# Attention window schedule re-timed (row maxima, negation, head masking, output fills) and the final fetches given one semaphore per batch

A Trainium2 kernel in raw Bass, reviewed for correctness before it was run.

## The reference

~~~python
import numpy as np
import jax
import jax.numpy as jnp
def _softmax(x, axis=-1):
    return jax.nn.softmax(x, axis=axis)
def _gelu(x):
    return jax.nn.gelu(x, approximate=True)
def _silu(x):
    return jax.nn.silu(x)
def _sigmoid(x):
    return jax.nn.sigmoid(x)
def _layernorm(x, axis=-1, eps=1e-05):
    m = jnp.mean(x, axis=axis, keepdims=True)
    v = jnp.var(x, axis=axis, keepdims=True)
    return (x - m) / jnp.sqrt(v + eps)
def _scatter_add(tgt, idx, src, axis=0):
    return tgt.at[idx].add(src)
def _segment_sum(src, seg, n):
    return jax.ops.segment_sum(src, seg, n)
kernel_name = 'mk_recurrent_d1_jaxref_r8_5b6736'
def setup_inputs(seed: int=0):
    np.random.seed(seed)
    _w = jnp.asarray
    def _L0_attn_setup():
        import jax, jax.numpy as jnp
        import numpy as np
        N_HEAD = 16
        PAGE_SIZE = 32
        ROPE_THETA = 10000.0
        def _rope_tables(T, D, dtype):
            inv = 1.0 / ROPE_THETA ** (np.arange(0, D, 2, dtype=np.float32) / D)
            ang = np.outer(np.arange(T, dtype=np.float32), inv)
            return (jnp.asarray(np.cos(ang), dtype), jnp.asarray(np.sin(ang), dtype))
        def _apply_rope(x, cos, sin):
            x1 = x[..., 0::2]
            x2 = x[..., 1::2]
            c = cos[None, :, None, :]
            s = sin[None, :, None, :]
            out = jnp.stack([x1 * c - x2 * s, x1 * s + x2 * c], axis=-1)
            return out.reshape(x.shape)
        key = jax.random.key(seed)
        ks = jax.random.split(key, 6)
        B, T, E = (2, 256, 128)
        L = E // 2
        sc = lambda fan: 1.0 / np.sqrt(fan)
        return {'x': jax.random.normal(ks[0], (B, T, E), jnp.float32), 'wq': jax.random.normal(ks[1], (E, E), jnp.float32) * sc(E), 'w_down': jax.random.normal(ks[2], (E, L), jnp.float32) * sc(E), 'wk_up': jax.random.normal(ks[3], (L, E), jnp.float32) * sc(L), 'wv_up': jax.random.normal(ks[4], (L, E), jnp.float32) * sc(L), 'wo': jax.random.normal(ks[5], (E, E), jnp.float32) * sc(E)}
    _L0_attn_in = _L0_attn_setup()
    def _L0_ffn_setup():
        import jax, jax.numpy as jnp
        import numpy as np
        B, F, D, H, E, K = (4, 256, 128, 256, 8, 2)
        key = jax.random.key(seed)
        ks = jax.random.split(key, 9)
        sc = lambda k, shape, fan_in: jax.random.normal(k, shape, jnp.float32) * fan_in ** (-0.5)
        return {'x': jax.random.normal(ks[0], (B, F, D), jnp.float32), 'rw1': sc(ks[1], (D, D), D), 'rb1': jnp.zeros((D,), jnp.float32), 'rw2': sc(ks[2], (D, E), D), 'rb2': jnp.zeros((E,), jnp.float32), 'ew1': sc(ks[3], (E, D, H), D), 'eb1': jnp.zeros((E, H), jnp.float32), 'ew2': sc(ks[4], (E, H, D), H), 'eb2': jnp.zeros((E, D), jnp.float32)}
    _L0_ffn_in = _L0_ffn_setup()
    _d = {'L0_attn_x': _L0_attn_in['x'], 'L0_attn_wq': _L0_attn_in['wq'], 'L0_attn_w_down': _L0_attn_in['w_down'], 'L0_attn_wk_up': _L0_attn_in['wk_up'], 'L0_attn_wv_up': _L0_attn_in['wv_up'], 'L0_attn_wo': _L0_attn_in['wo'], 'L0_ffn_rw1': _L0_ffn_in['rw1'], 'L0_ffn_rb1': _L0_ffn_in['rb1'], 'L0_ffn_rw2': _L0_ffn_in['rw2'], 'L0_ffn_rb2': _L0_ffn_in['rb2'], 'L0_ffn_ew1': _L0_ffn_in['ew1'], 'L0_ffn_eb1': _L0_ffn_in['eb1'], 'L0_ffn_ew2': _L0_ffn_in['ew2'], 'L0_ffn_eb2': _L0_ffn_in['eb2']}
    _x0 = _d['L0_attn_x']
    _d['L0_attn_x'] = jax.random.normal(jax.random.fold_in(jax.random.key(seed), 1), (8, 512, 128), dtype=_x0.dtype)
    del _x0
    return _d
def reference(L0_attn_x, L0_attn_wq, L0_attn_w_down, L0_attn_wk_up, L0_attn_wv_up, L0_attn_wo, L0_ffn_rw1, L0_ffn_rb1, L0_ffn_rw2, L0_ffn_rb2, L0_ffn_ew1, L0_ffn_eb1, L0_ffn_ew2, L0_ffn_eb2):
    def _L0_attn_ref(x, wq, w_down, wk_up, wv_up, wo):
        import jax, jax.numpy as jnp
        import numpy as np
        N_HEAD = 16
        PAGE_SIZE = 32
        ROPE_THETA = 10000.0
        def _rope_tables(T, D, dtype):
            inv = 1.0 / ROPE_THETA ** (np.arange(0, D, 2, dtype=np.float32) / D)
            ang = np.outer(np.arange(T, dtype=np.float32), inv)
            return (jnp.asarray(np.cos(ang), dtype), jnp.asarray(np.sin(ang), dtype))
        def _apply_rope(x, cos, sin):
            x1 = x[..., 0::2]
            x2 = x[..., 1::2]
            c = cos[None, :, None, :]
            s = sin[None, :, None, :]
            out = jnp.stack([x1 * c - x2 * s, x1 * s + x2 * c], axis=-1)
            return out.reshape(x.shape)
        B, T, E = x.shape
        H = N_HEAD
        D = E // H
        q = (x @ wq).reshape(B, T, H, D)
        lat = x @ w_down
        k = (lat @ wk_up).reshape(B, T, H, D)
        v = (lat @ wv_up).reshape(B, T, H, D)
        cos, sin = _rope_tables(T, D, x.dtype)
        q = _apply_rope(q, cos, sin)
        k = _apply_rope(k, cos, sin)
        scale = 1.0 / jnp.sqrt(jnp.asarray(D, x.dtype))
        scores = jnp.einsum('bqhd,bkhd->bhqk', q, k) * scale
        pages = jnp.arange(T) // PAGE_SIZE
        allowed = pages[None, :] <= pages[:, None]
        scores = jnp.where(allowed[None, None], scores, jnp.finfo(scores.dtype).min)
        attn = jax.nn.softmax(scores, axis=-1)
        out = jnp.einsum('bhqk,bkhd->bqhd', attn, v).reshape(B, T, E)
        return out @ wo
    def _L0_ffn_ref(x, rw1, rb1, rw2, rb2, ew1, eb1, ew2, eb2):
        import jax, jax.numpy as jnp
        import numpy as np
        B, F, D, H, E, K = (4, 256, 128, 256, 8, 2)
        b, f, d = x.shape
        t = x.reshape(b * f, d)
        logits = jax.nn.silu(t @ rw1 + rb1) @ rw2 + rb2
        vals, idx = jax.lax.top_k(logits, K)
        rows = jnp.arange(t.shape[0])[:, None]
        masked = jnp.full_like(logits, -jnp.inf).at[rows, idx].set(vals)
        w = jax.nn.softmax(masked, axis=1)
        eh = jax.nn.silu(jnp.einsum('td,edh->teh', t, ew1) + eb1[None])
        eo = jnp.einsum('teh,ehd->ted', eh, ew2) + eb2[None]
        y = t + jnp.einsum('te,ted->td', w, eo)
        return y.reshape(b, f, d)
    x = L0_attn_x
    xn = _layernorm(x, axis=-1)
    s = _L0_attn_ref(xn, L0_attn_wq, L0_attn_w_down, L0_attn_wk_up, L0_attn_wv_up, L0_attn_wo)
    g = _silu(_L0_ffn_ref(xn, L0_ffn_rw1, L0_ffn_rb1, L0_ffn_rw2, L0_ffn_rb2, L0_ffn_ew1, L0_ffn_eb1, L0_ffn_ew2, L0_ffn_eb2))
    x = x + s * g
    return x
_drawn_inputs = setup_inputs
def setup_inputs(seed=0):
    import zlib
    import numpy as np
    out = dict(_drawn_inputs(seed))
    spreads = {'L0_ffn_rb1': (0.0, 0.65),
     'L0_ffn_rb2': (0.0, 0.52),
     'L0_ffn_eb1': (0.0, 0.8),
     'L0_ffn_eb2': (0.0, 0.8)}
    factors = {}
    for name, (base, spread) in spreads.items():
        noise = np.random.default_rng([zlib.crc32(name.encode()), seed]).standard_normal(out[name].shape)
        drawn = base * np.exp(spread * noise) if base else spread * noise
        out[name] = jnp.asarray(drawn.astype(out[name].dtype))
    for name, factor in factors.items():
        out[name] = (out[name] * factor).astype(out[name].dtype)
    return out
~~~

## The kernel before

This version failed with a semaphore race:

~~~text
SemaphoreRace: DVE (I-6857) waits for semaphore $175 fetched >= 16, which can be met by SP (I-1110) (incremented it to 16) and also by SP (I-1128) (incremented it to 112): on hardware the wait may pass after either.
~~~

Parts that the change does not touch are left out, as marked.

~~~python
from contextlib import ExitStack
import numpy as np
import concourse.bass as bass
from concourse import mybir
F32 = mybir.dt.float32
F32R = mybir.dt.float32r
I32 = mybir.dt.int32
ALU = mybir.AluOpType
ACT = mybir.ActivationFunctionType
AX = mybir.AxisListType.X
P = 128
B, T, E = 8, 512, 128
H, D = 16, 8
L = E // 2
PAGE = 32
NE, HID = 8, 256
TT = T // P
NG = 4
GH = H // NG
HALVES = HID // P
NL1 = NE * HALVES
NSTEP = NG * 3
NEXP = NSTEP * 2
MAXIMA = ((0, (0, 1, 2, 3)), (1, (0, 1, 2, 3)), (2, (0, 1)), (2, (2, 3)), (3, (0, 1)), (3, (2, 3)))
NM = len(MAXIMA)
NMAX = NG * NM
SCALE = float(np.float32(1.0) / np.sqrt(np.float32(D)))
BIG = float(2.0 ** 100)
EPS = 1e-5
MASK0, MAX0 = 96, 96 + 3 * TT
MAX_SLOT = 8
NTOP = 11
NBANK = 6
BT = B * TT
ROWS = 256
NTILE = (2 * B * T + NE * (ROWS - 1)) // ROWS
MAX_FILL = B * T // ROWS
BURST = 4
W_RING = 2 * BURST
NBURST = -(-NTILE // BURST)
WPACK = HID + HALVES * E + E + HALVES
B2, B1 = HID + HALVES * E, HID + HALVES * E + E
ZERO = GH * T * 2
DVE_GROUPS = (0, 1)
def tiles_of(burst):
    return range(BURST * burst, min(NTILE, BURST * burst + BURST))
def maximum(G, m):
    return [("max", G // NG, NM * (G % NG) + m)] if G < NG * B else []
def opening():
    seq = [("prep", 0, 0), ("stats", 0, 0), ("norm", 0, 0), ("x_cols", 0, 0), ("proj", 0, 0), ("proj", 0, 1),
           ("split", 0, 0), ("split", 0, 1)]
    seq += [("stack", 0, g) for g in range(NG)]
    seq += [("consts", 0, 0), ("router", 0, 0), ("stats", 1, 0)] + [("norm", b, 0) for b in range(1, B)]
    seq += [("x_cols", 1, 0), ("values", 0, 0), ("logits", 0, 0), ("heads", 0, 0)]
    for b in range(1, B):
        seq += ([("x_cols", b + 1, 0)] if b + 1 < B else []) + [("router", b, 0)] + maximum(0, b - 1)[:b <= NM]
        seq += [("logits", b, 0)]
    seq += [("exp_table", 0, 0), ("negate", 0, 0), ("heads", 0, 1), ("neg_max", 0, 0)]
    return seq + [m for k in range(4) for m in maximum(1, k)]
def fills(b, g):
    late, nxt = b >= 1, b + 1 < B
    seq = [[], [], []]
    if g == 0:
        seq[0] += [("values", b, 0)] if late else []
        seq[0] += [("heads", b, 2)]
        seq[0] += [("x_cols", b + 1, 1)] if nxt else []
        seq[1] += [("proj", b + 1, 0)] if nxt else []
        seq[2] += [("proj", b + 1, 1), ("split", b + 1, 0)] if nxt else []
    elif g == 1:
        seq[0] += [("heads", b, 3)]
        seq[0] += [("split", b + 1, 1), ("stack", b + 1, 0)] if nxt else []
        seq[1] += [("out_rows", b - 1, 0)] if late else []
        seq[2] += [("out_rows", b - 1, 1)] if late else []
    elif g == 2:
        seq[0] += [("heads", b + 1, 0)] if nxt else []
        seq[0] += [("stack", b + 1, 1)] if nxt else []
        seq[1] += [("out_cols", b - 1, 0)] if late else []
        seq[2] += [("project", b - 1, 0)] if late else []
    else:
        seq[0] += [("heads", b + 1, 1)] if nxt else []
        seq[0] += [("stack", b + 1, 2)] if nxt else []
    if g == 0 and late:
        seq[0] += [("stack", b, 3)]
    return seq
ROUTE = [("top", 0, n) for n in range(NTOP)] + [("gap", 0, 0), ("count", 0, 0), ("ranks", 0, 0), ("places", 0, 0),
                                                 ("scatter", 0, 0), ("weights", 0, 0)]
FIRST_BURST = 9
GATHER_FROM = FIRST_BURST + NBURST + 1
COMBINE_FROM = GATHER_FROM + 3
def window(b, g, route):
    w = NG * b + g
    nb, ng = (w + 1) // NG, (w + 1) % NG
    ahead = [maximum(w + 1, 4) + maximum(w + 1, 5), maximum(w + 2, 0) + maximum(w + 2, 1),
             maximum(w + 2, 2) + maximum(w + 2, 3)]
    burst = w - FIRST_BURST
    run = 0 <= burst < NBURST
    seq = []
    if burst == -1:
        seq += [("load", i, k) for i in (0, 1) for k in tiles_of(i)]
    if GATHER_FROM <= w < GATHER_FROM + B:
        seq.append(("gather", w - GATHER_FROM, 0))
    for k, fill in enumerate(fills(b, g)):
        n = 3 * g + k
        if k == 2 and run:
            seq.append(("slots_in", burst, 0))
        seq += [("scores", b, 2 * n)] + ahead[k][0:1] + [("scores", b, 2 * n + 1)] + ahead[k][1:2]
        if k == 0 and nb < B:
            seq.append(("negate", nb, ng))
        if k == 1 and nb < B:
            seq.append(("neg_max", nb, ng))
        if n >= 1:
            seq.append(("pv", b, n - 1))
        elif b >= 1:
            seq.append(("pv", b - 1, NSTEP - 1))
        seq += fill
        for _ in range(4):
            if route:
                seq.append(route.pop(0))
    if run:
        seq += [("silu_table", burst, 0), ("layer1", burst, 0), ("layer1", burst, 1), ("layer2", burst, 0),
                ("layer2", burst, 1), ("exp_table", burst + 1, 0), ("store_rows", burst, 0)]
        if burst + 2 < NBURST:
            seq += [("load", burst + 2, k) for k in tiles_of(burst + 2)]
    if 0 <= w - COMBINE_FROM < B:
        seq.append(("combine", w - COMBINE_FROM, 0))
    if b == B - 1 and g >= 2:
        seq += [("fetch", c, 0) for c in range(3 * g - 6, 3 * g - 3)]
    return seq
def program():
    seq, route = opening(), list(ROUTE)
    for b in range(B):
        for g in range(NG):
            seq += window(b, g, route)
    last = B - 1
    seq += [("combine", c, 0) for c in range(max(0, NG * B - COMBINE_FROM), B)]
    seq += [("end_table", 0, 0), ("fetch", B - 2, 0), ("pv", last, NSTEP - 1), ("gate", 0, 0), ("gate", 1, 0),
            ("out_rows", last, 0), ("out_rows", last, 1), ("gate", 2, 0), ("gate", 3, 0), ("result", 0, 0),
            ("out_cols", last, 0), ("gate", 4, 0), ("gate", 5, 0), ("result", 1, 0), ("result", 2, 0),
            ("project", last, 0), ("gate", 6, 0), ("gate", 7, 0), ("fetch", last, 0)]
    return seq + [("result", b, 0) for b in range(3, B)]
STEPS = program()
BANKS = {"x_cols": 1, "proj": 2, "values": 1, "router": 1, "logits": 1, "max": 2, "scores": 2, "neg_max": 1, "out_rows": 2,
         "out_cols": 1, "project": 1, "ranks": 2, "slots_in": 2, "layer1": 2, "layer2": 2}
JOBS = [s for s in STEPS if s[0] in BANKS]
JOB_AT = {s: j for j, s in enumerate(JOBS)}
def counts():
    seen, count = {}, {}
    for s in STEPS:
        assert s not in count, s
        seen[s[0]] = count[s] = seen.get(s[0], 0) + 1
    return count
def placement():
    at, holder, place, freed = 0, [None] * NBANK, {}, {}
    for s in JOBS:
# ... lines 155 to 159 left out
        at = (at + n) % NBANK
    return place, freed
COUNT = counts()
PLACE, FREED = placement()
def build(nc, x, wq, w_down, wk_up, wv_up, wo, rw1, rb1, rw2, rb2, ew1, eb1, ew2, eb2,
          cos_t, sin_t, ident_c, key_rows, query_rows, head_mask, rank_c, out):
    ctx = ExitStack()
    with ctx:
        def sb(name, shape, dt=F32):
            return ctx.enter_context(nc.sbuf_tensor(name, shape, dt))
        def sem(name):
            return ctx.enter_context(nc.semaphore(name))
        def dram(name, shape):
            return nc.dram_tensor(name, shape, F32).ap()
# ... lines 174 to 210 left out
        row_max = sb("row_max", [P, NG, TT, GH])
        neg_max = sb("neg_max", [P, NG, TT, MAX_SLOT])
        v_cols = sb("v_cols", [P, TT, H, 32])
        probs = sb("probs", [P, 2, GH, T])
# ... lines 215 to 221 left out
        w_ring = area[:, 0:W_RING * WPACK].rearrange("p (k w) -> p k w", k=W_RING)
        s_all = x_all
        slots = area[:, W_RING * WPACK:].rearrange("p (k a d) -> p k a d", k=W_RING, a=2)
        work = sb("work", [P, BURST * (HALVES * ROWS + ROWS)])
# ... lines 226 to 243 left out
        slot_rows = dram("slot_rows", (NTILE * ROWS, E))
        y_rows = dram("y_rows", (NTILE * ROWS, E))
        s_rows = dram("s_rows", (B, P, TT * E))
        ring = ctx.enter_context(nc.psum_tensor("ring", [P, NBANK, T], F32))
        wide = [ctx.enter_context(nc.psum_tensor(f"wide{i}", [P, T], F32)) for i in range(2)]
        s_x0, s_x, s_att_w, s_kv_w, s_const, s_table, s_rw, s_pack, zeroed = (
            sem(n) for n in ("s_x0", "s_x", "s_att_w", "s_kv_w", "s_const", "s_table", "s_rw", "s_pack", "zeroed"))
        prep_dve, prep_pe, prep_act, prep_pool = sem("prep_dve"), sem("prep_pe"), sem("prep_act"), sem("prep_pool")
        var_ready, rstd_ready, xn_ready = sem("var_ready"), sem("rstd_ready"), sem("xn_ready")
        shift_ready = sem("shift_ready")
        x_col_ready, rope_ready, roped_ready = sem("x_col_ready"), sem("rope_ready"), sem("roped_ready")
        hi_ready, lo_ready = sem("hi_ready"), sem("lo_ready")
        q_in = [sem(f"q_in{g}") for g in range(NG)]
        k_in = [sem(f"k_in{g}") for g in range(NG)]
        neg_in = [sem(f"neg_in{g}") for g in range(NG)]
        heads_ready = [sem(f"heads_ready{g}") for g in range(NG)]
        slot_full, max_done, exp_done = sem("slot_full"), sem("max_done"), sem("exp_done")
        neg_ready, neg_rows_ready = sem("neg_ready"), sem("neg_rows_ready")
        pv_done, o_done, v_ready = sem("pv_done"), sem("o_done"), sem("v_ready")
        rows_ready, o_t_ready, s_ready, s_stored = sem("rows_ready"), sem("o_t_ready"), sem("s_ready"), sem("s_stored")
        r_ready, logits_read, gap_ready, tanh_ready = (
            sem("r_ready"), sem("logits_read"), sem("gap_ready"), sem("tanh_ready"))
        counted, ranks_read, place_ready, tiles_ready, weights_ready = (
            sem("counted"), sem("ranks_read"), sem("place_ready"), sem("tiles_ready"), sem("weights_ready"))
        scattered = sem("scattered")
        w_in_ring = [sem(f"w_in_ring{k}") for k in range(W_RING)]
        slots_ready, hidden_ready, y_ready, y_stored = (
            sem("slots_ready"), sem("hidden_ready"), sem("y_ready"), sem("y_stored"))
        pairs_in = [sem(f"pairs_in{k}") for k in range(2)]
        mixed, fetched, x_again, gated, stored = (
            sem("mixed"), sem("fetched"), sem("x_again"), sem("gated"), sem("stored"))
        result_ready = sem("result_ready")
        dve_step, pool_step, act_step = sem("dve_step"), sem("pool_step"), sem("act_step")
        done_of = {"x_cols": x_col_ready, "proj": rope_ready, "values": v_ready, "router": r_ready, "logits": logits_read,
                   "max": max_done, "scores": exp_done, "neg_max": neg_rows_ready, "out_rows": rows_ready,
                   "out_cols": o_t_ready, "project": s_ready, "ranks": ranks_read, "slots_in": slots_ready,
                   "layer1": hidden_ready, "layer2": y_ready}
        def take(pe, step):
            for prev in FREED[step]:
                pe.wait_ge(done_of[prev[0]], COUNT[prev])
            return ring[:, PLACE[step], :]
        def wait_full(eng, step):
            eng.wait_ge(slot_full, JOB_AT[step] + 1)
            return ring[:, PLACE[step], :]
        def run(do):
            for kind, b, n in STEPS:
                if kind in do:
                    do[kind](b, n)
        def halves_of(burst, q):
            return [k % BURST for k in tiles_of(burst) if k % BURST // 2 == q]
        block = ctx.enter_context(nc.Block())
        @block.sync
        def _(sp):
            tokens = x.rearrange("b (t p) e -> p b t e", p=P)
            tiles = x_all.rearrange("p (b t) e -> p b t e", b=B)
            sp.dma_start(tiles[:, 0], tokens[:, 0]).then_inc(s_x0, 16)
            sp.dma_start(ident[:], ident_c).then_inc(s_att_w, 16)
            sp.dma_start(w_in[:, 0, :], wq).then_inc(s_att_w, 16)
            sp.dma_start(w_in[:, 1, 0:L], w_down).then_inc(s_kv_w, 16)
            sp.dma_start(kv_up[:, 0:E], wk_up).then_inc(s_kv_w, 16)
# ... lines 304 to 310 left out
            for t in range(TT):
                sp.dma_start(tiles[:, 1:B, t, :], tokens[:, 1:B, t]).then_inc(s_x, 16)
            sp.dma_start(rank[:], rank_c.partition_broadcast(P)).then_inc(s_rw, 16)
            sp.dma_start(rb2_bc[:], rb2.partition_broadcast(P)).then_inc(s_rw, 16)
# ... lines 315 to 317 left out
            sp.dma_start(rb1_col[:], rb1.unsqueeze(1), allow_slow_non_contiguous=True).then_inc(s_rw, 16)
            def stack(b, g):
                if b >= 1:
                    sp.wait_ge(pv_done, NSTEP * (b - 1) + 3 * g + 3)
# ... lines 322 to 333 left out
            def maxima(b, g):
                sp.wait_ge(neg_rows_ready, NG * b + g + 1)
                sp.dma_start(q_stack[MAX0:MAX0 + MAX_SLOT, g, :].bitcast(F32), neg_rows[:, g, :]).then_inc(neg_in[g], 16)
            def load(burst, k):
                if k == 0:
                    sp.wait_ge(s_pack, 16 * 6)
                    sp.wait_ge(tiles_ready, 1)
                    sp.wait_ge(scattered, 16 * 2 * BT)
                if burst >= 2:
                    sp.wait_ge(y_ready, 2 * burst - 2)
                expert = sp.value_load(tile_e[0:1, k:k + 1], min_val=0, max_val=NE - 1)
                sp.dma_start(w_ring[:, k % W_RING, :],
                             w_pack[bass.ds(expert, 1)].rearrange("o p w -> (o p) w")).then_inc(w_in_ring[k % W_RING], 16)
                sp.dma_start(slots[:, k % W_RING, :, :], slot_rows[ROWS * k:ROWS * k + ROWS, :].rearrange(
                    "(a p) d -> p a d", p=P)).then_inc(w_in_ring[k % W_RING], 16)
            def store_rows(burst, _):
                sp.wait_ge(y_ready, 2 * burst + 2)
                for k in tiles_of(burst):
                    sp.dma_start(y_rows[ROWS * k:ROWS * k + ROWS, :].rearrange("(a p) d -> p a d", p=P),
                                 y_out[:, k % BURST, :, :]).then_inc(y_stored, 16)
            def project(b, _):
                sp.wait_ge(s_ready, b + 1)
                sp.dma_start(s_rows[b], s_sb[:].rearrange("p t e -> p (t e)")).then_inc(s_stored, 16)
            def fetch(b, _):
                if b == 0:
                    sp.wait_ge(y_ready, 2 * NBURST)
                    sp.wait_ge(heads_ready[NG - 1], GH * B)
                    sp.wait_ge(lo_ready, 2 * B)
                sp.wait_ge(s_stored, 16 * b + 16)
                sp.dma_start(s_all[:, TT * b:TT * b + TT, :].rearrange("p t e -> p (t e)"), s_rows[b]).then_inc(fetched, 16)
                half = rope_t[:].rearrange("p a c t -> p (a c) t") if b < NG else k_stack[:]
                sp.dma_start(half[:, b % NG, :].rearrange("p (t e) -> p t e", e=E), tokens[:, b]).then_inc(x_again, 16)
            def result(b, _):
                sp.wait_ge(result_ready, b + 1)
                sp.dma_start(out[b].rearrange("(t p) e -> p t e", p=P), s_all[:, TT * b:TT * b + TT, :]).then_inc(stored, 16)
            run({"stack": stack, "neg_max": maxima, "load": load, "store_rows": store_rows, "project": project,
                 "fetch": fetch, "result": result})
            sp.wait_ge(stored, 16 * B)
        @block.tensor
        def _(pe):
            mm, turned = nc.tensor.matmul, nc.tensor.transpose
            def prep(b, n):
                pe.wait_ge(s_att_w, 32)
                pe.wait_ge(s_kv_w, 48)
                turned(wide[0][0:L, 0:E], w_in[:, 1, 0:L], ident[:]).then_inc(prep_pe, 1)
                pe.wait_ge(prep_act, 1)
                mm(wide[0][:, 0:2 * E], wd_t, kv_up, start=True, stop=True).then_inc(prep_pe, 1)
            def x_cols(b, n):
                pe.wait_ge(xn_ready, b + 1)
                ps = take(pe, ("x_cols", b, n))
                for t in range(TT):
                    last = turned(ps[:, 0, t * P:(t + 1) * P], xn[:, TT * b + t, :], ident[:])
                last.then_inc(slot_full, 1)
            def proj(b, which):
                pe.wait_ge(x_col_ready, COUNT[("x_cols", b, 1 if b else 0)])
                if b == 0:
                    pe.wait_ge(prep_dve, 2)
                ps = take(pe, ("proj", b, which))
                for term in range(2):
                    last = mm(ps[:, term, :], w_att[:, 2 * which + term, :], x_col[:, b % 2, :], start=True, stop=True)
                last.then_inc(slot_full, 1)
            def values(b, n):
                ps = take(pe, ("values", b, n))
                for t in range(TT):
                    last = mm(ps[:, 0, t * E:(t + 1) * E], x_col[:, b % 2, t * P:(t + 1) * P], w_v[:], start=True, stop=True)
                last.then_inc(slot_full, 1)
            def router(b, n):
                pe.wait_ge(x_col_ready, COUNT[("x_cols", b, 0)])
                if b == 0:
                    pe.wait_ge(s_rw, 16 * 6)
# ... lines 404 to 417 left out
            def max_scores(b, m):
                g, (i, heads) = m // NM, MAXIMA[m % NM]
                if m % NM == 0:
                    pe.wait_ge(q_in[g], 48 * b + 48)
                    pe.wait_ge(heads_ready[g], GH * b + GH)
                ps = take(pe, ("max", b, m))
                width = max(2, i + 1) * P
                for k, r in enumerate(heads):
                    at = k * 2 * T // len(heads)
                    last = mm(ps[:, at // T, at % T:at % T + width], q_stack[0:MAX0, g, i * P:(i + 1) * P],
                              k_head[0:MAX0, GH * g + r, 0:width], start=True, stop=True)
                last.then_inc(slot_full, 1)
            def neg_max_t(b, g):
                pe.wait_ge(neg_ready, NG * b + g + 1)
                ps = take(pe, ("neg_max", b, g))
                for i in range(TT):
                    last = turned(ps[0:MAX_SLOT, 0, i * P:(i + 1) * P], neg_max[:, g, i, :], ident[:])
                last.then_inc(slot_full, 1)
            def scores(b, e):
                n, half = divmod(e, 2)
                g, j = divmod(n, 3)
                if j == 0 and half == 0:
                    pe.wait_ge(neg_in[g], 16 * b + 16)
                ps = take(pe, ("scores", b, e))
                for r in range(2):
                    h = GH * g + 2 * half + r
                    if j < 2:
                        last = mm(ps[:, r, j * P:T], k_head[:, h, j * P:(j + 1) * P], q_stack[:, g, j * P:T],
                                  start=True, stop=True)
                    else:
                        mm(ps[:, r, 0:2 * P], k_head[:, h, 3 * P:T], q_stack[:, g, 2 * P:T], start=True, stop=True)
                        last = mm(ps[:, r, 2 * P:T], k_head[:, h, 2 * P:3 * P], q_stack[:, g, 2 * P:T],
                                  start=True, stop=True)
                last.then_inc(slot_full, 1)
            def pv(b, n):
                g, j = divmod(n, 3)
                if n == 0:
                    pe.wait_ge(v_ready, b + 1)
                    if b == 0:
                        pe.wait_ge(prep_dve, 3)
                if j == 0 and NG * b + g >= 2:
                    pe.wait_ge(o_done, NG * b + g - 1)
                pe.wait_ge(exp_done, NEXP * b + 2 * n + 2)
                parts = ((j, j * P, j * P),) if j < 2 else ((2, 2 * P, 2 * P), (3, P, 3 * P))
                for tile, src, dst in parts:
                    for r in range(GH):
# ... lines 464 to 466 left out
                last.then_inc(pv_done, 1)
            def out_rows(b, half):
                if half == 0:
                    pe.wait_ge(o_done, NG * b + NG)
                ps = take(pe, ("out_rows", b, half))
                for k in range(2):
                    for g in range(NG):
                        i = 2 * half + k
                        last = turned(ps[:, k, g * P:(g + 1) * P], o_cols[:, g, i * P:(i + 1) * P], ident[:])
                last.then_inc(slot_full, 1)
            def out_cols(b, n):
                pe.wait_ge(rows_ready, 2 * b + 2)
                ps = take(pe, ("out_cols", b, n))
                for t in range(TT):
                    last = turned(ps[:, 0, t * P:(t + 1) * P], o_rows[:, t, :], ident[:])
                last.then_inc(slot_full, 1)
            def project(b, n):
                pe.wait_ge(o_t_ready, b + 1)
                ps = take(pe, ("project", b, n))
                for t in range(TT):
                    last = mm(ps[:, 0, t * E:(t + 1) * E], o_t[:, t * P:(t + 1) * P], w_in[:, 3, :], start=True, stop=True)
# ... lines 488 to 506 left out
            def layer2(burst, q):
# ... lines 508 to 514 left out
                last.then_inc(slot_full, 1)
            run({"prep": prep, "x_cols": x_cols, "proj": proj, "values": values, "router": router, "logits": logits,
                 "ranks": ranks, "max": max_scores, "neg_max": neg_max_t, "scores": scores, "pv": pv, "out_rows": out_rows,
                 "out_cols": out_cols, "project": project, "slots_in": slots_in, "layer1": layer1, "layer2": layer2})
        @block.scalar
        def _(act):
# ... lines 521 to 527 left out
            def silu_table(b, n):
                load_table(ACT.Silu)
            def exp_table(b, n):
                load_table(ACT.Exp)
            def prep(b, n):
# ... lines 533 to 550 left out
            def norm(b, n):
                if b == 0:
                    return
                act.wait_ge(shift_ready, 1)
                for t in range(TT * b, TT * b + TT):
                    last = activation(xn[:, t, :], x_all[:, t, :], ACT.Identity, scale=rstd[:, t:t + 1],
                                      bias=shift[:, t:t + 1])
                last.then_inc(xn_ready, 1)
            def x_cols(b, n):
                ps = wait_full(act, ("x_cols", b, n))
                copy(x_col[:, b % 2, :], ps[:, 0, :]).then_inc(x_col_ready, 1)
            def router(b, n):
# ... lines 563 to 569 left out
            def neg_max_t(b, g):
                ps = wait_full(act, ("neg_max", b, g))
                if b >= 1:
                    act.wait_ge(neg_in[g], 16 * b)
                elif g == 0:
                    act.wait_ge(prep_dve, 3)
                copy(neg_rows[:, g, :], ps[0:MAX_SLOT, 0, :]).then_inc(neg_rows_ready, 1)
            def heads(b, g):
                if g in DVE_GROUPS:
                    return
                act.wait_ge(k_in[g], 48 * b + 48)
                if b >= 1:
# ... lines 582 to 585 left out
            def scores(b, e):
                n, half = divmod(e, 2)
                lo = (0, P, P)[n % 3]
                if b == 0 and e == 0:
                    act.wait_ge(zeroed, 16 * -(-(NTILE * ROWS // P * E) // ZERO))
                if NSTEP * b + n >= 2:
                    act.wait_ge(pv_done, NSTEP * b + n - 1)
                ps = wait_full(act, ("scores", b, e))
                activation(probs[:, n % 2, 2 * half:2 * half + 2, lo:T], ps[:, :, lo:T], ACT.Exp,
                           scale=SCALE).then_inc(exp_done, 1)
            def out_cols(b, n):
                ps = wait_full(act, ("out_cols", b, n))
                copy(o_t[:], ps[:, 0, :]).then_inc(o_t_ready, 1)
            def project(b, n):
                ps = wait_full(act, ("project", b, n))
                if b >= 1:
                    act.wait_ge(s_stored, 16 * b)
# ... lines 603 to 614 left out
            def gate(b, n):
                act.wait_ge(mixed, b + 1)
                activation(xn[:, TT * b:TT * b + TT, :], xn[:, TT * b:TT * b + TT, :], ACT.Silu).then_inc(gated, 1)
            run({"prep": prep, "norm": norm, "consts": consts, "x_cols": x_cols, "router": router, "gap": gap, "neg_max": neg_max_t, "heads": heads,
                 "scores": scores, "out_cols": out_cols, "project": project, "silu_table": silu_table,
                 "exp_table": exp_table, "end_table": silu_table, "slots_in": slots_in, "layer1": layer1, "gate": gate})
        @block.vector
        def _(dve):
            V = nc.vector
# ... lines 624 to 650 left out
            def row_stats(first, n):
                lo, hi = (TT, BT) if first else (0, TT)
                if first:
                    dve.wait_ge(s_x, 16 * TT)
                else:
                    dve.wait_ge(s_x0, 16)
                cut = slice(lo, hi)
# ... lines 658 to 671 left out
            def norm(b, n):
                if b:
                    return
                dve.wait_ge(rstd_ready, 1)
                for t in range(TT * b, TT * b + TT):
                    ins = ts(xn[:, t, :], x_all[:, t, :], mean[:, t:t + 1], rstd[:, t:t + 1], ALU.subtract, ALU.mult)
                ins.then_inc(xn_ready, 1)
            def proj(b, which):
                ps = wait_full(dve, ("proj", b, which))
                if b == 0 and which == 0:
                    dve.wait_ge(s_table, 32)
                tt(rope_t[:, which], ps[:], turn[:], ALU.mult).then_inc(rope_ready, 1)
            def split(b, which):
                dve.wait_ge(rope_ready, 2 * b + which + 1)
                tt(roped[:, which, :], rope_t[:, which, 0, :], rope_t[:, which, 1, :],
                   ALU.add).then_inc(roped_ready, 1)
                if which == 0 and b >= 1:
                    for g in range(NG):
                        dve.wait_ge(q_in[g], 48 * b)
# ... lines 691 to 694 left out
                tt(roped_lo[:, which, :], roped[:, which, :], roped_hi[:, which, :].bitcast(F32),
                   ALU.subtract).then_inc(lo_ready, 1)
            def heads(b, g):
                if g not in DVE_GROUPS:
                    return
                dve.wait_ge(k_in[g], 48 * b + 48)
                if b >= 1:
# ... lines 702 to 705 left out
            def max_scores(b, m):
                g, (i, heads) = m // NM, MAXIMA[m % NM]
                ps = wait_full(dve, ("max", b, m)).rearrange("p a (c w) -> p (a c) w", w=2 * T // len(heads))
                reduce(row_max[:, g, i, heads[0]:heads[-1] + 1], ps[:, :, 0:(i + 1) * P], AX, ALU.max).then_inc(max_done, 1)
            def negate(b, g):
                dve.wait_ge(max_done, NMAX * b + NM * (g + 1))
                link(ts(neg_max[:, g, :, 0:GH].bitcast(F32R), row_max[:, g], -1.0, None, ALU.mult))
                stt(out=neg_max[:, g, :, GH:2 * GH].bitcast(F32R), in0=row_max[:, g], scalar=-1.0,
                    in1=neg_max[:, g, :, 0:GH], op0=ALU.mult, op1=ALU.subtract).then_inc(neg_ready, 1)
            def pv(b, n):
                g, j = divmod(n, 3)
                if j == 2:
                    dve.wait_ge(pv_done, NSTEP * b + n + 1)
                    V.tensor_copy(o_cols[:, g, :], wide[g % 2][:]).then_inc(o_done, 1)
            def values(b, n):
                ps = wait_full(dve, ("values", b, n))
                if b >= 1:
                    dve.wait_ge(pv_done, NSTEP * b)
                V.tensor_copy(v_cols[:, :, :, 0:D],
                              ps[:, 0, :].rearrange("p (t h d) -> p t h d", t=TT, h=H)).then_inc(v_ready, 1)
            def out_rows(b, half):
                ps = wait_full(dve, ("out_rows", b, half))
                cols = ps[:].rearrange("p k (h c) -> p k h c", h=H)
                two = slice(2 * half, 2 * half + 2)
                link(V.reciprocal(inv_sum[:, two, :], cols[:, :, :, D]))
                tt(o_rows[:, two, :].rearrange("p k (h d) -> p k h d", h=H), cols[:, :, :, 0:D],
                   inv_sum[:, two, :].unsqueeze(3).to_broadcast([P, 2, H, D]), ALU.mult).then_inc(rows_ready, 1)
            def over_experts(ap):
                return ap.unsqueeze(2).to_broadcast([P, BT, NE])
            def logits(b, n):
                ps = wait_full(dve, ("logits", b, n))
# ... lines 737 to 740 left out
            def top_two(b, n):
# ... lines 742 to 753 left out
                elif m == 4:
                    link(tt(one, key, over_experts(top[:, 2 + k, :]), ALU.is_equal))
                else:
                    link(stt(out=lg[:, 5], in0=one, scalar=-3.0e38, in1=a, op0=ALU.mult, op1=ALU.add))
            def gap(b, n):
# ... lines 759 to 796 left out
                link(reduce(tile_f[:], ends, AX, ALU.add))
                ts(tile_e[:], tile_f[:], float(NE - 1), None, ALU.min).then_inc(tiles_ready, 1)
            def weights(b, n):
                dve.wait_ge(tanh_ready, 1)
                ts(pair_w[:, 0, :], top[:, 5, :], -0.5, 0.5, ALU.mult, ALU.add)
                ts(pair_w[:, 1, :], top[:, 5, :], 0.5, 0.5, ALU.mult, ALU.add).then_inc(weights_ready, 1)
            def layer2(burst, q):
                ps = wait_full(dve, ("layer2", burst, q))
                if burst >= 1:
                    dve.wait_ge(y_stored, 16 * BURST * burst)
                for c in halves_of(burst, q):
                    last = tt(y_out[:, c], ps[:, c % 2, 0:ROWS].rearrange("p (a d) -> p a d", a=2),
                              w_ring[:, BURST * (burst % 2) + c, B2:B2 + E].unsqueeze(1).to_broadcast([P, 2, E]), ALU.add)
                last.then_inc(y_ready, 1)
            def combine(b, n):
                dve.wait_ge(pairs_in[b % 2], 16 * 2 * TT * (b // 2 + 1))
                if b == 0:
                    dve.wait_ge(weights_ready, 1)
                for which in range(2):
                    for t in range(TT):
                        at = TT * b + t
                        ins = stt(out=xn[:, at, :], in0=pair_in[:, b % 2, which, t * E:(t + 1) * E],
                                  scalar=pair_w[:, which, at:at + 1], in1=xn[:, at, :], op0=ALU.mult, op1=ALU.add)
                    if which == 0:
                        link(ins)
                ins.then_inc(mixed, 1)
            def result(b, n):
                both = slice(TT * b, TT * b + TT)
                dve.wait_ge(gated, b + 1)
                dve.wait_ge(fetched, 16 * b + 16)
                dve.wait_ge(x_again, 16 * b + 16)
                link(tt(s_all[:, both, :], s_all[:, both, :], xn[:, both, :], ALU.mult))
                half = rope_t[:].rearrange("p a c t -> p (a c) t") if b < NG else k_stack[:]
                tt(s_all[:, both, :], s_all[:, both, :], half[:, b % NG, :].rearrange("p (t e) -> p t e", e=E),
                   ALU.add).then_inc(result_ready, 1)
            run({"prep": prep, "consts": consts, "stats": row_stats, "norm": norm, "proj": proj, "split": split, "heads": heads,
                 "max": max_scores, "negate": negate, "pv": pv, "values": values, "out_rows": out_rows, "logits": logits,
                 "top": top_two, "gap": gap, "count": count, "ranks": ranks, "places": places, "weights": weights,
                 "layer2": layer2, "combine": combine, "result": result})
        @block.gpsimd
        def _(pool):
            G = nc.gpsimd
            G.iota(lane[:], pattern=[[1, P]], base=0, channel_multiplier=0, allow_small_or_imprecise_dtypes=True)
            G.iota(lane_of[:], pattern=[[0, 1]], base=0, channel_multiplier=1, allow_small_or_imprecise_dtypes=True)
            G.iota(steps16[:], pattern=[[ROWS, MAX_FILL]], base=0, channel_multiplier=0,
                   allow_small_or_imprecise_dtypes=True)
            G.iota(tile_no[:], pattern=[[1, NTILE]], base=0, channel_multiplier=0,
                   allow_small_or_imprecise_dtypes=True)
            G.memset(v_cols[:], 0.0).then_inc(prep_pool, 1)
            G.memset(probs[:], 0.0).then_inc(prep_pool, 1)
            def row_stats(first, n):
                pool.wait_ge(var_ready, first + 1)
                pool.wait_ge(prep_dve, 1)
                cut = slice(TT, BT) if first else slice(0, TT)
                G.tensor_tensor(rstd[:, cut], var_eps[:, cut], half_exp[:, cut], ALU.pow).then_inc(rstd_ready, 1)
                if first:
                    pool.wait_ge(rstd_ready, 2)
                    G.tensor_tensor(shift[:, cut], mean_neg[:, cut], rstd[:, cut], ALU.mult).then_inc(shift_ready, 1)
            def scatter(b, n):
                pool.wait_ge(place_ready, 1)
# ... lines 857 to 862 left out
            def gather(b, n):
                if b == 0:
                    pool.wait_ge(y_stored, 16 * NTILE)
                if b >= 2:
                    pool.wait_ge(mixed, b - 1)
                for t in range(TT):
                    for which in range(2):
# ... lines 870 to 874 left out
_INS = ["L0_attn_x", "L0_attn_wq", "L0_attn_w_down", "L0_attn_wk_up", "L0_attn_wv_up", "L0_attn_wo",
        "L0_ffn_rw1", "L0_ffn_rb1", "L0_ffn_rw2", "L0_ffn_rb2", "L0_ffn_ew1", "L0_ffn_eb1", "L0_ffn_ew2",
        "L0_ffn_eb2"]
def shape_constants():
    inv = 1.0 / 10000.0 ** (np.arange(0, D, 2, dtype=np.float32) / D)
    ang = np.outer(np.arange(T, dtype=np.float32), inv)
    spread = lambda a: np.ascontiguousarray(np.tile(np.repeat(a.T.astype(np.float32), 2, axis=0), (H, 1)))
# ... lines 882 to 892 left out
    for r in range(GH):
        head_mask[:, r] = ((row < MASK0) & (row % 32 // D == r)) | ((row >= MASK0) & (row < MAX0)) | (
            (row >= MAX0) & (row < MAX0 + MAX_SLOT) & ((row - MAX0) % GH == r))
    return {"cos_t": spread(np.cos(ang)), "sin_t": spread(np.sin(ang)), "ident_c": np.eye(P, dtype=np.float32),
            "key_rows": key_rows, "query_rows": query_rows, "head_mask": head_mask,
            "rank_c": np.arange(NE, 0, -1).astype(np.float32)}
def kernel(**inputs):
# ... lines 900 to 903 left out
    for name, a in [(n, np.ascontiguousarray(inputs[n])) for n in _INS] + list(shape_constants().items()):
        arrays[f"in_{name}"] = a
        args.append(nc.dram_tensor(f"in_{name}", a.shape, mybir.dt.from_np(a.dtype), kind="ExternalInput").ap())
    args.append(nc.dram_tensor("out_0", (B, T, E), F32, kind="ExternalOutput").ap())
    build(nc, *args)
    return run_bass_kernel_spmd(nc, [arrays], core_ids=[0]).results[0]["out_0"]
~~~

## The change

The kernel runs layernorm, paged-causal attention, a top-2 expert layer and the gated residual in raw Bass, with one static list `STEPS` that every engine walks in order. The change gives each batch its own `fetched[b]` and `x_again[b]` semaphore, so that each closing wait in `result` can be met by one DMA only. It also re-times the attention windows. The maxima of the next group finish in the window just before they are used, `negate` and `neg_max` move behind the `pv` of the middle step, and `heads`, `stack`, `out_cols` and `project` are spread more evenly over the first two sub-steps.

~~~diff
--- before.py
+++ after.py
@@ -54,32 +54,30 @@
     seq += [("x_cols", 1, 0), ("values", 0, 0), ("logits", 0, 0), ("heads", 0, 0)]
     for b in range(1, B):
         seq += ([("x_cols", b + 1, 0)] if b + 1 < B else []) + [("router", b, 0)] + maximum(0, b - 1)[:b <= NM]
         seq += [("logits", b, 0)]
-    seq += [("exp_table", 0, 0), ("negate", 0, 0), ("heads", 0, 1), ("neg_max", 0, 0)]
-    return seq + [m for k in range(4) for m in maximum(1, k)]
+    return seq + [("exp_table", 0, 0), ("negate", 0, 0), ("heads", 0, 1), ("neg_max", 0, 0)] + maximum(1, 0) + maximum(1, 1)
 def fills(b, g):
     late, nxt = b >= 1, b + 1 < B
     seq = [[], [], []]
     if g == 0:
-        seq[0] += [("values", b, 0)] if late else []
-        seq[0] += [("heads", b, 2)]
-        seq[0] += [("x_cols", b + 1, 1)] if nxt else []
+        seq[0] += ([("values", b, 0)] if late else []) + ([("x_cols", b + 1, 1)] if nxt else [])
         seq[1] += [("proj", b + 1, 0)] if nxt else []
+        seq[1] += [("heads", b, 2)]
         seq[2] += [("proj", b + 1, 1), ("split", b + 1, 0)] if nxt else []
     elif g == 1:
-        seq[0] += [("heads", b, 3)]
         seq[0] += [("split", b + 1, 1), ("stack", b + 1, 0)] if nxt else []
+        seq[1] += [("heads", b, 3)]
         seq[1] += [("out_rows", b - 1, 0)] if late else []
         seq[2] += [("out_rows", b - 1, 1)] if late else []
     elif g == 2:
+        seq[0] += [("out_cols", b - 1, 0)] if late else []
         seq[0] += [("heads", b + 1, 0)] if nxt else []
-        seq[0] += [("stack", b + 1, 1)] if nxt else []
-        seq[1] += [("out_cols", b - 1, 0)] if late else []
-        seq[2] += [("project", b - 1, 0)] if late else []
+        seq[1] += [("stack", b + 1, 1)] if nxt else []
+        seq[1] += [("project", b - 1, 0)] if late else []
     else:
         seq[0] += [("heads", b + 1, 1)] if nxt else []
-        seq[0] += [("stack", b + 1, 2)] if nxt else []
+        seq[1] += [("stack", b + 1, 2)] if nxt else []
     if g == 0 and late:
         seq[0] += [("stack", b, 3)]
     return seq
 ROUTE = [("top", 0, n) for n in range(NTOP)] + [("gap", 0, 0), ("count", 0, 0), ("ranks", 0, 0), ("places", 0, 0),
@@ -89,10 +87,10 @@
 COMBINE_FROM = GATHER_FROM + 3
 def window(b, g, route):
     w = NG * b + g
     nb, ng = (w + 1) // NG, (w + 1) % NG
-    ahead = [maximum(w + 1, 4) + maximum(w + 1, 5), maximum(w + 2, 0) + maximum(w + 2, 1),
-             maximum(w + 2, 2) + maximum(w + 2, 3)]
+    ahead = [maximum(w + 1, 2) + maximum(w + 1, 3), maximum(w + 1, 4) + maximum(w + 1, 5),
+             maximum(w + 2, 0) + maximum(w + 2, 1)]
     burst = w - FIRST_BURST
     run = 0 <= burst < NBURST
     seq = []
     if burst == -1:
@@ -103,20 +101,20 @@
         n = 3 * g + k
         if k == 2 and run:
             seq.append(("slots_in", burst, 0))
         seq += [("scores", b, 2 * n)] + ahead[k][0:1] + [("scores", b, 2 * n + 1)] + ahead[k][1:2]
-        if k == 0 and nb < B:
-            seq.append(("negate", nb, ng))
-        if k == 1 and nb < B:
-            seq.append(("neg_max", nb, ng))
         if n >= 1:
             seq.append(("pv", b, n - 1))
         elif b >= 1:
             seq.append(("pv", b - 1, NSTEP - 1))
+        if k == 1 and nb < B:
+            seq.append(("negate", nb, ng))
         seq += fill
         for _ in range(4):
             if route:
                 seq.append(route.pop(0))
+        if k == 1 and nb < B:
+            seq.append(("neg_max", nb, ng))
     if run:
         seq += [("silu_table", burst, 0), ("layer1", burst, 0), ("layer1", burst, 1), ("layer2", burst, 0),
                 ("layer2", burst, 1), ("exp_table", burst + 1, 0), ("store_rows", burst, 0)]
         if burst + 2 < NBURST:
@@ -269,10 +267,11 @@
         w_in_ring = [sem(f"w_in_ring{k}") for k in range(W_RING)]
         slots_ready, hidden_ready, y_ready, y_stored = (
             sem("slots_ready"), sem("hidden_ready"), sem("y_ready"), sem("y_stored"))
         pairs_in = [sem(f"pairs_in{k}") for k in range(2)]
-        mixed, fetched, x_again, gated, stored = (
-            sem("mixed"), sem("fetched"), sem("x_again"), sem("gated"), sem("stored"))
+        mixed, gated, stored = sem("mixed"), sem("gated"), sem("stored")
+        fetched = [sem(f"fetched{b}") for b in range(B)]
+        x_again = [sem(f"x_again{b}") for b in range(B)]
         result_ready = sem("result_ready")
         dve_step, pool_step, act_step = sem("dve_step"), sem("pool_step"), sem("act_step")
         done_of = {"x_cols": x_col_ready, "proj": rope_ready, "values": v_ready, "router": r_ready, "logits": logits_read,
                    "max": max_done, "scores": exp_done, "neg_max": neg_rows_ready, "out_rows": rows_ready,
@@ -359,11 +358,11 @@
                     sp.wait_ge(y_ready, 2 * NBURST)
                     sp.wait_ge(heads_ready[NG - 1], GH * B)
                     sp.wait_ge(lo_ready, 2 * B)
                 sp.wait_ge(s_stored, 16 * b + 16)
-                sp.dma_start(s_all[:, TT * b:TT * b + TT, :].rearrange("p t e -> p (t e)"), s_rows[b]).then_inc(fetched, 16)
+                sp.dma_start(s_all[:, TT * b:TT * b + TT, :].rearrange("p t e -> p (t e)"), s_rows[b]).then_inc(fetched[b], 16)
                 half = rope_t[:].rearrange("p a c t -> p (a c) t") if b < NG else k_stack[:]
-                sp.dma_start(half[:, b % NG, :].rearrange("p (t e) -> p t e", e=E), tokens[:, b]).then_inc(x_again, 16)
+                sp.dma_start(half[:, b % NG, :].rearrange("p (t e) -> p t e", e=E), tokens[:, b]).then_inc(x_again[b], 16)
             def result(b, _):
                 sp.wait_ge(result_ready, b + 1)
                 sp.dma_start(out[b].rearrange("(t p) e -> p t e", p=P), s_all[:, TT * b:TT * b + TT, :]).then_inc(stored, 16)
             run({"stack": stack, "neg_max": maxima, "load": load, "store_rows": store_rows, "project": project,
@@ -822,10 +821,10 @@
                 ins.then_inc(mixed, 1)
             def result(b, n):
                 both = slice(TT * b, TT * b + TT)
                 dve.wait_ge(gated, b + 1)
-                dve.wait_ge(fetched, 16 * b + 16)
-                dve.wait_ge(x_again, 16 * b + 16)
+                dve.wait_ge(fetched[b], 16)
+                dve.wait_ge(x_again[b], 16)
                 link(tt(s_all[:, both, :], s_all[:, both, :], xn[:, both, :], ALU.mult))
                 half = rope_t[:].rearrange("p a c t -> p (a c) t") if b < NG else k_stack[:]
                 tt(s_all[:, both, :], s_all[:, both, :], half[:, b % NG, :].rearrange("p (t e) -> p t e", e=E),
                    ALU.add).then_inc(result_ready, 1)
~~~

## The check

The check is the build for the chip, then a run in the instruction-level simulator with its race detector on. The run must end, and the outputs must be finite and agree with the reference within bounds. The ways it can end:

A. it passes
B. a data race: two accesses to the same memory (SBUF, PSUM or DRAM) that nothing orders, a PSUM bank conflict among them
C. a semaphore race: a wait that different increments can meet, or an increment or clear that is not ordered with a wait and can change what the wait sees
D. deadlock or hang: instructions wait on each other for ever, whether the build finds the cycle, the simulator stops, or the run times out
E. NaN or inf turns up in an output or on the way
F. wrong values: finite, but they differ from the reference by more than the check allows
G. a read of memory that was never written or still holds another tile's data, or an access out of bounds
H. the build refuses the kernel: no space, an operand or instruction that the hardware rules do not allow, or a check of the builder such as low-precision accumulation
I. the chip stops the program with an error

## The review, before the run

**The reported race.** Several `fetch` DMAs were in flight on one semaphore. The Trainium skill (DMA: Bandwidth & Descriptors) asks for one semaphore per in-flight slot. Now `fetched[b]` and `x_again[b]` each receive one 16 and have one wait, `dve.wait_ge(fetched[b], 16)` or its `x_again` twin. The visible declarations grow from 83 semaphores to 97. `fetched` was $175, so the range stays under 256. Closed.

**Other DMA counters.**
- `s_stored`: ACT waits `16 * b` before rewriting `s_sb`, so its increments form a chain.
- `neg_in[g]`: one DMA at a time, behind ACT's `neg_in` wait.
- `pairs_in`: gated by `mixed`.
- `stored`: only the final total is awaited.

**Maxima counts.** The opening issues G=0 in full and G=1 m=0,1. Window w issues G=w+1 m=2..5 in k=0,1 and G=w+2 m=0,1 in k=2. At `negate` for G=w+1 exactly 6(w+2) maxima precede it. That equals `NMAX * b + NM * (g + 1)`. Safe.

**Deadlock.** Every moved wait points backwards in `STEPS`:
- `heads(b,2)` and `heads(b,3)` at k=1 precede the first maxima of their group at k=2 of the same window. `heads(b+1,0)` and `heads(b+1,1)` at k=0 do too.
- `stack(b+1,1)` at (b,2) k=1 needs `pv(b,5)` at (b,2) k=0. `stack(b+1,2)` needs `pv(b,8)` at (b,3) k=0. `stack(b,3)` needs `pv(b-1,11)` at (b,0) k=0.
- `negate` precedes `neg_max`, and scores of that group start in the next window.
- `split(b+1,0)` needs `stack(b,3)`, two sub-steps earlier.

**Ring banks.** Placement and `FREED` are recomputed from the new order, and each `take` waits on an earlier job.

**Reuse in flight.** `q_stack` and `k_head` are protected by `pv_done`, and `neg_rows` by `neg_in`. `row_max` and `neg_max` are reused four windows later. `k_stack` and `rope_t` are reused for `x_again` after `heads_ready[NG-1]` and `lo_ready`. DVE's last heads are ordered through `negate(7,1)`, PE and ACT. Safe.

**`o_cols`, the least trustworthy place.** The writer is DVE `pv`, at j==2: `V.tensor_copy(o_cols[:, g, :], wide[g % 2][:])`. The index has no batch and there is no wait for the earlier reader. The reader is PE `out_rows`, which transposes `o_cols[:, g, i*P:(i+1)*P]` for all four groups.

- `fills` puts `("out_rows", b - 1, 0)` and `("out_rows", b - 1, 1)` in window (b,1) at k=1 and k=2.
- Window (b,1) at k=0 has n=3, so it emits `("pv", b, 2)`: g=0, j=2. DVE therefore copies batch b's group 0 into `o_cols[:, 0]` before PE reads that slot for batch b-1.
- PE's wait is `o_done >= NG*b` for that step. It is a lower bound and still holds at NG*b+1.
- This is not a matter of timing. In k=1 the jobs before `out_rows` are scores, max A, scores, max B, two banks each on a six-bank ring. `out_rows` therefore takes a bank of max A and waits its `max_done`. DVE runs max A after the copy. The overwrite is ordered before the read, so the race detector has nothing to report.

Batches 0..6 therefore take heads 0-3 from the next batch. `inv_sum` comes from the same overwritten column sums, so the numbers stay finite and plausible. Only batch 7 is right, since its `out_rows` sit in the tail. The placement was already there before this change, but that version stopped at the semaphore race.

Size: attention outputs are about 0.1 to 0.3 per element, and a quarter of the heads are unrelated data. After `wo` and the gate the error is a few hundredths rms, larger on the first pages. The hi/lo float32r arithmetic keeps rounding far below that.

**Remaining numerics.** The softmax maximum path and in-place `result` with its `link` look right. No NaN source is visible.

Chances: A 10%, B 5%, C 4%, D 3%, E 1%, F 74%, G 1%, H 1%, I 1%.

Forecast: F.

## The result

The version gave wrong values.

~~~text
output 0 (8, 512, 128): relative error 8.987e-02 (under 2e-2 is asked for); farthest at (3, 2, 110): 0.11285746097564697 for 3.025367021560669
~~~

## The repair

A later version passed the same check. Against the failing version:

~~~diff
--- before.py
+++ after.py
@@ -57,24 +57,23 @@
         seq += [("logits", b, 0)]
     return seq + [("exp_table", 0, 0), ("negate", 0, 0), ("heads", 0, 1), ("neg_max", 0, 0)] + maximum(1, 0) + maximum(1, 1)
 def fills(b, g):
     late, nxt = b >= 1, b + 1 < B
     seq = [[], [], []]
     if g == 0:
         seq[0] += ([("values", b, 0)] if late else []) + ([("x_cols", b + 1, 1)] if nxt else [])
         seq[1] += [("proj", b + 1, 0)] if nxt else []
         seq[1] += [("heads", b, 2)]
+        seq[1] += [("out_rows", b - 1, 0), ("out_rows", b - 1, 1)] if late else []
         seq[2] += [("proj", b + 1, 1), ("split", b + 1, 0)] if nxt else []
     elif g == 1:
         seq[0] += [("split", b + 1, 1), ("stack", b + 1, 0)] if nxt else []
         seq[1] += [("heads", b, 3)]
-        seq[1] += [("out_rows", b - 1, 0)] if late else []
-        seq[2] += [("out_rows", b - 1, 1)] if late else []
     elif g == 2:
         seq[0] += [("out_cols", b - 1, 0)] if late else []
         seq[0] += [("heads", b + 1, 0)] if nxt else []
         seq[1] += [("stack", b + 1, 1)] if nxt else []
         seq[1] += [("project", b - 1, 0)] if late else []
     else:
         seq[0] += [("heads", b + 1, 1)] if nxt else []
         seq[1] += [("stack", b + 1, 2)] if nxt else []
     if g == 0 and late:
~~~

## Which parts matter

Each of these was run through the same check:

- only the part of the repair at lines 66 to 66 (from `seq[2] += [("proj", b + 1, 1), ("split", b + 1, 0)] if nxt else []`) of the failing version: was refused by the build ("AssertionError: ('out_rows', 0, 0) /   line 161, in <module>: COUNT = counts() /   line 148, in counts: assert s not in count, s")
- only the part of the repair at lines 70 to 71 (from `seq[1] += [("out_rows", b - 1, 0)] if late else []`) of the failing version: deadlocked ("DeadlockException: Deadlock detected! / simulate(): machine quiescent with 15 timeline(s) still parked — deadlock: /   core 0 I-177: parked on SemWait { wait: SyncWait { sync_type: semaphore, id: 148, ant_name: Some("s_ready"), wait_mode: sem_ge_imm, wait_value: Some(1), wait_reg: None }, receive_overhead_ns: 0 }")

## Why

**The fault.** `o_cols` has one slot per group and no batch index. DVE `pv` fills it at j == 2 with `V.tensor_copy(o_cols[:, g, :], wide[g % 2][:]).then_inc(o_done, 1)` and waits for no earlier reader. The reader is PE `out_rows`, which transposes all four groups of one batch. `fills` places `("out_rows", b - 1, 0)` and `("out_rows", b - 1, 1)` in the fills of window (b,1), at k=1 and k=2.

**The order of events for one b from 1 to 7.**
1. In window (b,0), k=0 emits `("pv", b - 1, NSTEP - 1)`. That is group 3, j=2, and it brings `o_done` to NG*b. All four slots now hold batch b-1.
2. In window (b,1), k=0 has n=3 and emits `("pv", b, n - 1)`, which is `pv(b,2)`: g=0, j=2. DVE overwrites `o_cols[:, 0]` with batch b, and `o_done` becomes NG*b+1.
3. In window (b,1), k=1, PE reaches `out_rows(b-1,0)`. Its wait, `pe.wait_ge(o_done, NG * b + NG)` with b-1 put in, asks for NG*b. That is a lower bound and still holds after the overwrite.

Batches 0 to 6 therefore take group 0, heads 0-3, from the next batch. The column sums behind `inv_sum` come from the same overwritten slot, so nothing becomes NaN. Batch 7's `out_rows` are in the tail with no later `pv`. The tool's farthest point, (3, 2, 110), lies in batch 3, which fits.

**Why no race was reported.** The ring appears to order the overwrite before the read. Before `out_rows` takes its bank, PE waits for `max_done` of a job that DVE handles after the copy. Lines of `placement` are left out, so the exact bank is inferred.

**The repair.** Both `out_rows` entries move to window (b,0), k=1. There they follow `pv(b-1,11)`, so the `o_done` wait is met with exactly NG*b. They precede `pv(b,2)` in `STEPS`. DVE runs its own `out_rows` first, and those wait on `slot_full` for both PE transposes. Only then does DVE copy into `o_cols[:, 0]`. This is a cure: the read is now finished before the slot is reused.

**The two parts.** They are the two halves of one move, and neither stands alone.
- With line 66 only, each `out_rows` step of batches 0 to 6 is listed twice, and `assert s not in count, s` stops the build at `('out_rows', 0, 0)`.
- With lines 70 to 71 only, `out_rows` for batches 0 to 6 vanishes. PE stops in `out_cols(0)` at `pe.wait_ge(rows_ready, 2 * b + 2)`, which asks for 2. The only increments left come from `out_rows` of batch 7, and their PE transposes stand later in PE's own list. `project(0)` never runs. The printed wait on `s_ready` with value 1 fits `sp.wait_ge(s_ready, b + 1)` at b=0, downstream of that stop.

**What has nothing to do with it.** The per-batch `fetched` and `x_again` semaphores, the new maxima order, and the moved `negate`, `neg_max`, `heads`, `stack`, `out_cols` and `project` all stay in the passing version. The `out_rows` placement and the `pv` before the fills already stood in the version before, which stopped at its semaphore race.

**Not settled.** No run shows the values of that earlier version, nor the error left after the repair. Leaving one half at k=2 of window (b,0), or giving `o_cols` a second buffer if SBUF has room for it, should also serve (not run).

## On a chip

Yes: each engine walks the same list, and the ring's waits appear to hold PE's transposes back until DVE has copied the next batch, on a chip too, so heads 0-3 of batches 0 to 6 would be wrong with no error raised. This rests on the kernel's code, with the bank hand-over partly inferred because lines of `placement` are left out; no chip run is shown.

## The review in hindsight

The review named the cause and the letter. The deciding step was to place the one writer and the one reader of `o_cols` in the list: "Window (b,1) at k=0 has n=3, so it emits `("pv", b, 2)`: g=0, j=2", ahead of `out_rows` of batch b-1 at k=1. It then saw that the `o_done` wait "is a lower bound and still holds at NG*b+1". The ring argument separated F from B by explaining why the overwrite is ordered and so not reported as a race.

It also looked beyond the changed lines and found a placement older than the change, hidden until then by the semaphore race.

Two steps were looser. "`out_rows` therefore takes a bank of max A" is stated as fact, though it depends on placement lines that are left out. The size, "a few hundredths rms", rested on a guessed scale for the attention outputs; the tool printed a relative error of 8.987e-02, which is another measure. Neither changed the forecast.

## What to carry to other kernels

When a software-pipelined schedule reads a buffer one batch late, find the next write to the same slot in the step list and check that the reader stands before it and that the writer waits, directly or through other waits, until the reader has finished. A wait of the form "count at least n" shows that the data was produced, and says nothing about whether it has since been overwritten. If other waits happen to order the overwrite before the read, the race detector has no race to report there, and it is left to the comparison of values to show the fault. After a version that stopped early on another error, check the unchanged schedule too, since that error may have hidden older faults.
